# Expert routing split into an early and a late token range, with an early TensorE warm-up and reordered start-up work

A Trainium2 kernel in raw Bass, reviewed for correctness before it was run.

## The reference

~~~python
import numpy as np
import jax
import jax.numpy as jnp
def _softmax(x, axis=-1):
    return jax.nn.softmax(x, axis=axis)
def _gelu(x):
    return jax.nn.gelu(x, approximate=True)
def _silu(x):
    return jax.nn.silu(x)
def _sigmoid(x):
    return jax.nn.sigmoid(x)
def _layernorm(x, axis=-1, eps=1e-05):
    m = jnp.mean(x, axis=axis, keepdims=True)
    v = jnp.var(x, axis=axis, keepdims=True)
    return (x - m) / jnp.sqrt(v + eps)
def _scatter_add(tgt, idx, src, axis=0):
    return tgt.at[idx].add(src)
def _segment_sum(src, seg, n):
    return jax.ops.segment_sum(src, seg, n)
kernel_name = 'mk_flamingo_gated_d1_seqx_r4_dd8f09'
def setup_inputs(seed: int=0):
    np.random.seed(seed)
    _w = jnp.asarray
    def _rec_inputs():
        import jax
        import jax.numpy as jnp
        _rk = jax.random.key(seed)
        x = 7.22e-05 + 1 * jax.random.normal(jax.random.fold_in(_rk, 1), (8, 256, 256), jnp.float32)
        _lenS = 256 - jax.random.randint(jax.random.fold_in(_rk, 7), (8,), 0, max(1, 256 // 4) + 1, jnp.int32)
        _lenS2 = 120 - jax.random.randint(jax.random.fold_in(_rk, 8), (8,), 0, max(1, 120 // 4) + 1, jnp.int32)
        _ctx_1024P = jax.random.normal(jax.random.fold_in(_rk, 11), (8, 16, 256), jnp.float32)
        _ctx_1024c = jax.random.dirichlet(jax.random.fold_in(_rk, 511), 0.3 * jnp.ones((16,), jnp.float32), (8, 120))
        _ctx_1024t = jnp.einsum('bsk,bkd->bsd', _ctx_1024c, _ctx_1024P)
        _ctx_1024t = _ctx_1024t * jax.lax.rsqrt(jnp.mean(jnp.square(_ctx_1024t)) + 1e-12) * 0.953939
        ctx_1024 = 4.13588e-05 + 0.999923 * (_ctx_1024t + 0.3 * jax.random.normal(jax.random.fold_in(_rk, 611), (8, 120, 256), jnp.float32))
        _g = jax.random.normal(jax.random.fold_in(_rk, 9001), (2, 1), jnp.float32)
        _g = jnp.sign(_g) * jnp.maximum(jnp.abs(_g), 1.0) + (_g == 0) * 1.0
        g_xattn = _g[0]
        g_ffn = _g[1]
        return (x, ctx_1024, g_xattn, g_ffn)
    x, ctx_1024, g_xattn, g_ffn = _rec_inputs()
    def _L0_xattn_setup():
        import jax, jax.numpy as jnp
        import numpy as np
        Q_HEADS, KV_HEADS, DIMS = (16, 4, 256)
        HEAD_DIM = DIMS // Q_HEADS
        GROUPS = Q_HEADS // KV_HEADS
        ROPE_BASE = 10000.0
        def rope(x):
            s, d = (x.shape[-2], x.shape[-1])
            inv_freq = 1.0 / ROPE_BASE ** (jnp.arange(0, d, 2, dtype=jnp.float32) / d)
            ang = jnp.arange(s, dtype=jnp.float32)[:, None] * inv_freq[None, :]
            cos, sin = (jnp.cos(ang), jnp.sin(ang))
            x1, x2 = (x[..., 0::2], x[..., 1::2])
            out = jnp.stack([x1 * cos - x2 * sin, x1 * sin + x2 * cos], axis=-1)
            return out.reshape(x.shape).astype(x.dtype)
        key = jax.random.key(seed)
        k1, k2, k3, k4, k5, k6 = jax.random.split(key, 6)
        B, S, E = (4, 512, 256)
        q = jax.random.normal(k1, (B, S, E), dtype=jnp.float32)
        kv = jax.random.normal(k2, (B, S, E), dtype=jnp.float32)
        sc = 1.0 / np.sqrt(E)
        Wq = jax.random.normal(k3, (E, Q_HEADS, HEAD_DIM), dtype=jnp.float32) * sc
        Wk = jax.random.normal(k4, (E, KV_HEADS, HEAD_DIM), dtype=jnp.float32) * sc
        Wv = jax.random.normal(k5, (E, KV_HEADS, HEAD_DIM), dtype=jnp.float32) * sc
        Wo = jax.random.normal(k6, (HEAD_DIM, E), dtype=jnp.float32) / np.sqrt(HEAD_DIM)
        return {'q': q, 'kv': kv, 'Wq': Wq, 'Wk': Wk, 'Wv': Wv, 'Wo': Wo}
    _L0_xattn_all = _L0_xattn_setup()
    _L0_xattn_in = {k: v for k, v in _L0_xattn_all.items() if k in ('Wq', 'Wk', 'Wv', 'Wo')}
    del _L0_xattn_all
    def _L0_ffn_setup():
        import jax, jax.numpy as jnp
        import numpy as np
        TOP_K = 2
        key = jax.random.key(seed)
        k1, k2, k3, k4 = jax.random.split(key, 4)
        B, S, H, I, E = (2, 512, 256, 1024, 8)
        return {'hidden_states': jax.random.normal(k1, (B, S, H), jnp.float32), 'gate_w': jax.random.normal(k2, (E, H), jnp.float32) * 0.02, 'gate_up_proj': jax.random.normal(k3, (E, 2 * I, H), jnp.float32) * 0.02, 'down_proj': jax.random.normal(k4, (E, H, I), jnp.float32) * 0.02}
    _L0_ffn_all = _L0_ffn_setup()
    _L0_ffn_in = {k: v for k, v in _L0_ffn_all.items() if k in ('gate_w', 'gate_up_proj', 'down_proj')}
    del _L0_ffn_all
    return {'x': x, 'ctx_1024': ctx_1024, 'g_xattn': g_xattn, 'g_ffn': g_ffn, 'L0_xattn_Wq': _L0_xattn_in['Wq'], 'L0_xattn_Wk': _L0_xattn_in['Wk'], 'L0_xattn_Wv': _L0_xattn_in['Wv'], 'L0_xattn_Wo': _L0_xattn_in['Wo'], 'L0_ffn_gate_w': _L0_ffn_in['gate_w'], 'L0_ffn_gate_up_proj': _L0_ffn_in['gate_up_proj'], 'L0_ffn_down_proj': _L0_ffn_in['down_proj']}
def reference(x, ctx_1024, g_xattn, g_ffn, L0_xattn_Wq, L0_xattn_Wk, L0_xattn_Wv, L0_xattn_Wo, L0_ffn_gate_w, L0_ffn_gate_up_proj, L0_ffn_down_proj):
    import jax
    import jax.numpy as jnp
    def _L0_xattn_ref(q, kv, Wq, Wk, Wv, Wo):
        import jax, jax.numpy as jnp
        import numpy as np
        Q_HEADS, KV_HEADS, DIMS = (16, 4, 256)
        HEAD_DIM = DIMS // Q_HEADS
        GROUPS = Q_HEADS // KV_HEADS
        ROPE_BASE = 10000.0
        def rope(x):
            s, d = (x.shape[-2], x.shape[-1])
            inv_freq = 1.0 / ROPE_BASE ** (jnp.arange(0, d, 2, dtype=jnp.float32) / d)
            ang = jnp.arange(s, dtype=jnp.float32)[:, None] * inv_freq[None, :]
            cos, sin = (jnp.cos(ang), jnp.sin(ang))
            x1, x2 = (x[..., 0::2], x[..., 1::2])
            out = jnp.stack([x1 * cos - x2 * sin, x1 * sin + x2 * cos], axis=-1)
            return out.reshape(x.shape).astype(x.dtype)
        B, S, E = q.shape
        qh = jnp.einsum('bse,ehd->bshd', q, Wq)
        kh = jnp.einsum('bse,ehd->bshd', kv, Wk)
        vh = jnp.einsum('bse,ehd->bshd', kv, Wv)
        qh = qh.reshape(B, S, KV_HEADS, GROUPS, HEAD_DIM).transpose(0, 3, 2, 1, 4)
        kh = kh.transpose(0, 2, 1, 3)
        vh = vh.transpose(0, 2, 1, 3)
        qh = rope(qh)
        kh = rope(kh)
        scores = jnp.einsum('bghsd,bhad->bhsa', qh, kh)
        attn = jax.nn.softmax(scores / HEAD_DIM ** 0.5, axis=-1)
        out = jnp.einsum('bhsa,bhad->bhsd', attn, vh)
        out = out.mean(axis=1)
        return out @ Wo
    def _L0_ffn_ref(hidden_states, gate_w, gate_up_proj, down_proj):
        import jax, jax.numpy as jnp
        import numpy as np
        TOP_K = 2
        B, S, H = hidden_states.shape
        E = gate_w.shape[0]
        x = hidden_states.reshape(-1, H)
        T = x.shape[0]
        probs = jax.nn.softmax(x @ gate_w.T, axis=-1)
        w, idx = jax.lax.top_k(probs, TOP_K)
        w = w / jnp.sum(w, axis=-1, keepdims=True)
        combine = jnp.zeros((T, E), x.dtype).at[jnp.arange(T)[:, None], idx].add(w)
        def step(acc, inputs):
            gup, dn, ce = inputs
            g, u = jnp.split(x @ gup.T, 2, axis=-1)
            acc = acc + ce[:, None] * (jax.nn.silu(g) * u @ dn.T)
            return (acc, None)
        out, _ = jax.lax.scan(step, jnp.zeros_like(x), (gate_up_proj, down_proj, combine.T))
        return out.reshape(B, S, H)
    x = x + jnp.tanh(g_xattn[0]) * _L0_xattn_ref(_layernorm(x, axis=-1), ctx_1024, L0_xattn_Wq, L0_xattn_Wk, L0_xattn_Wv, L0_xattn_Wo)
    x = x + jnp.tanh(g_ffn[0]) * _L0_ffn_ref(_layernorm(x, axis=-1), L0_ffn_gate_w, L0_ffn_gate_up_proj, L0_ffn_down_proj)
    return x
_drawn_inputs = setup_inputs
def setup_inputs(seed=0):
    import zlib
    import numpy as np
    out = dict(_drawn_inputs(seed))
    spreads = {}
    factors = {'L0_ffn_gate_w': 8.211}
    for name, (base, spread) in spreads.items():
        noise = np.random.default_rng([zlib.crc32(name.encode()), seed]).standard_normal(out[name].shape)
        drawn = base * np.exp(spread * noise) if base else spread * noise
        out[name] = jnp.asarray(drawn.astype(out[name].dtype))
    for name, factor in factors.items():
        out[name] = (out[name] * factor).astype(out[name].dtype)
    return out
~~~

## The kernel before

This version passed the check below.

Parts that the change does not touch are left out, as marked.

~~~python
from contextlib import ExitStack
import numpy as np
import concourse.bass as bass
from concourse import mybir
F32 = mybir.dt.float32
F32R = mybir.dt.float32r
BF16 = mybir.dt.bfloat16
I32 = mybir.dt.int32
ALU = mybir.AluOpType
ACT = mybir.ActivationFunctionType
AX = mybir.AxisListType
P = 128
B, S, D = 8, 256, 256
A = 120
KVH, GROUPS, HD = 4, 4, 16
E, I = 8, 1024
T = B * S
NT = T // P
TB = S // P
KC = D // P
HR = 2 * HD
EPS = 1e-5
NBLK = (2 * T + E * (P - 1)) // P
NCOL = NBLK + 3
FULL = 2 * T // P
XW = D + E
PAIRS = (FULL - 1) // 2
HALF = I // 2
JH = HALF // P
GU = KC * 2 * I
DN = (I // P) * D
RING = 4
CODES = 8 * (E - 2) + 7
PIECE = GU // 2
assert DN == PIECE
CONSTS = {}
# ... lines 37 to 44 left out
NCONST = _const_columns()
KPART = 2 * KC * P + KC * KVH * HD + KC * E + 2
NSMALL = KPART + KC * GROUPS * P
def build_program(nc, x_d, ctx_d, small_d, wo_d, gu_d, dn_d, const_d, out_d):
    xn2_d = nc.dram_tensor("xn2_scratch", (T + P, XW), F32, kind="Internal").ap()
    ctx = ExitStack()
    with ctx:
        def sb(name, shape, dt=F32):
            return ctx.enter_context(nc.sbuf_tensor(name, shape, dt))
        def sem(name):
            return ctx.enter_context(nc.semaphore(name))
# ... lines 56 to 134 left out
        bank = [ctx.enter_context(nc.psum_tensor(f"bank{i}", [P, 512], F32)) for i in range(8)]
# ... lines 136 to 176 left out
        def dn_part(where, part, col, n):
            flat = dn[:, :, :, :].rearrange("p s q n -> p (s q n)")
            return flat[:, bass.ds(where * (2 * DN) + (part * DN + col), n)]
        def piece_of(where, part, p):
            return gu_part(where, part, p * PIECE, PIECE) if p < 2 else dn_part(where, part, 0, DN)
        @block.sync
        def _(sp):
            HB = 4 * A
# ... lines 185 to 187 left out
            sp.dma_start(x[:, 0:TB, :], x_v[:, 0:TB, :]).then_inc(x_in[0], 16)
            sp.dma_start(const[:, :], const_d).then_inc(const_in, 16)
            sp.dma_start(raw_wq, small_d[:, KPART:NSMALL].rearrange("p (c g n) -> p c g n", c=KC, g=GROUPS))\
              .then_inc(wq_in, 16)
# ... lines 192 to 195 left out
            def load_piece(q):
                e, p = divmod(q, 3)
                if e >= 1:
                    sp.wait_ge(w_lo, q - 2)
                src = gu_d[e][:, p * PIECE:(p + 1) * PIECE] if p < 2 else dn_d[e]
                sp.dma_start(wraw[:, p * PIECE:(p + 1) * PIECE], src).then_inc(w_in[p], 16)
            for q in range(3):
                load_piece(q)
# ... lines 204 to 213 left out
                sp.dma_start(xn2_v[:, TB * b:TB * b + TB, :], xn2[:, :, :]).then_inc(xn2_out, 16)
                if 1 <= b <= 3:
                    load_piece(b + 2)
            sp.wait_ge(wdense_ready, 1)
            sp.dma_start(xn2_d[0:T, D:XW].rearrange("(t p) e -> p t e", p=P), wdense[:, :, :]).then_inc(wdense_out, 16)
            for q in range(6, 3 * E):
                load_piece(q)
            sp.wait_ge(out_init, 16 * B)
            sp.wait_ge(zero_out, 16)
            sp.wait_ge(all_landed, 1)
        @block.gpsimd
        def _(pool):
            nc.gpsimd.memset(zrow, 0.0).then_inc(zrow_ready, 1)
            nc.gpsimd.memset(ones_bf[:, :], 1.0).then_inc(pool_step, 1)
            nc.gpsimd.memset(expo[:, :], -0.5).then_inc(zrow_ready, 1)
            pool.sem_inc(y_free, RING)
            def split_low(e, p):
                pool.wait_ge(w_hi, 3 * e + (p + 1))
                where = e & 1
                nc.gpsimd.tensor_tensor(piece_of(where, 1, p), wraw[:, p * PIECE:(p + 1) * PIECE],
                                        piece_of(where, 0, p), ALU.subtract).then_inc(w_lo, 1)
            n_step = [1]
            def rsqrt(done, b, var, out, sig):
                pool.wait_ge(done, TB * (b + 1))
                n_step[0] += 1
                tmp = vareps[:, n_step[0] % 2, :]
                nc.gpsimd.tensor_scalar(tmp, var[:, TB * b:TB * b + TB, 1], EPS, None, ALU.add).then_inc(pool_step, 1)
                pool.wait_ge(pool_step, n_step[0])
                nc.gpsimd.tensor_tensor(out[:, TB * b:TB * b + TB], tmp, expo[:, 0:1].broadcast_to([P, TB]),
                                        ALU.pow).then_inc(sig, 1)
                pool.wait_ge(sig, b + 1)
            def spread_keys(b):
# ... lines 246 to 248 left out
                mask = c("headmask").rearrange("p (h a) -> p h a", h=KVH)
                nc.gpsimd.tensor_tensor(kbd[:, b % 2, :, :],
                                        krot[:, b, :].rearrange("p (o a) -> p o a", o=1).broadcast_to([P, KVH, A]),
                                        mask, ALU.mult).then_inc(kbd_ready, 1)
            pool.wait_ge(zrow_ready, 2)
            rsqrt(moments1, 0, mv, rstd, rstd_ready)
            pool.wait_ge(const_in, 16)
            spread_keys(0)
            rsqrt(moments1, 1, mv, rstd, rstd_ready)
# ... lines 258 to 271 left out
            for m in range(8):
                t, k = NT - 4 + m // 2, m % 2
                nc.gpsimd.tensor_scalar(oh_pool[:, m, :], c("iota"), slot_f[:, 1, k * NT + t:k * NT + t + 1], None,
                                        ALU.is_equal).then_inc(onehot_pool, 1)
            def gather(g, r):
                nc.gpsimd.tensor_copy(idx_g[:, :], idx[:, bass.ds(g, 1)]).then_inc(idx_g_ready, 1)
                pool.wait_ge(idx_g_ready, g + 1)
                pool.sem_inc(index_settled, 1)
                nc.gpsimd.indirect_dma_start(
                    out=xg_flat[:, r * XW:(r + 1) * XW], out_offset=None, in_=xn2_d,
                    in_offset=bass.IndirectOffsetOnAxis(ap=idx_g[:, :], axis=0)).then_inc(x_gathered, 16)
            def scatter(n, r):
                pool.wait_ge(y_out, n + 1)
                nc.gpsimd.tensor_copy(idx_s[:, :], idx[:, bass.ds(n, 1)]).then_inc(idx_s_ready, 1)
                pool.wait_ge(idx_s_ready, n + 1)
                pool.sem_inc(index_settled, 1)
                nc.gpsimd.indirect_dma_start(
                    out=out_d, out_offset=bass.IndirectOffsetOnAxis(ap=idx_s[:, :], axis=0),
                    in_=y[:, r, :], in_offset=None, compute_op=ALU.add).then_inc(y_added, 16)
            def middle_piece(s):
                v = pool.value_load(tab[0:1, 1, bass.ds(s, 1)], min_val=0, max_val=CODES)
# ... lines 293 to 321 left out
            SURE = (FULL - 1) // RING
# ... lines 323 to 331 left out
            ROUNDS = (NBLK - 1) // RING
# ... lines 333 to 337 left out
            pool.wait_ge(x_gathered, 16 * (last + RING))
            pool.wait_ge(y_added, 16 * (last + 1))
            pool.sem_inc(all_landed, 1)
        @block.scalar
        def _(act):
            act.wait_ge(wkv_in, 16)
            nc.scalar.activation(tg[:, :], gates, ACT.Tanh).then_inc(tanh_ready, 1)
            def split_high(e, p):
                act.wait_ge(w_in[p], (e + 1) * 16)
                where = e & 1
                nc.scalar.activation(piece_of(where, 0, p), wraw[:, p * PIECE:(p + 1) * PIECE],
                                     ACT.Copy).then_inc(w_hi, 1)
            def copy_xnT(b):
                act.wait_ge(xnT_psum, b + 1)
                if b >= 1:
                    act.wait_ge(q_psum, b)
                nc.scalar.activation(xnT[:, :, :].rearrange("p c s -> p (c s)"), bank[0][:, :],
                                     ACT.Copy).then_inc(xnT_ready, 1)
            def exponentials(b, j):
                act.wait_ge(negmax_ready, TB * b + j + 1)
                if b >= 1:
                    act.wait_ge(pT_psum, 2 * b)
                for hh in range(KVH):
                    nc.scalar.activation(probs[:, j, hh, :], bank[2 + j][:, hh * A:(hh + 1) * A], ACT.Exp,
                                         bias=negmax[:, j, hh:hh + 1], scale=HD ** -0.5,
                                         accum_out=den[:, j, hh:hh + 1]).then_inc(exp_done, 1)
            copy_xnT(0)
            for t in range(B + 2):
                if t + 1 < B and t >= 1:
                    copy_xnT(t + 1)
                if t < B:
                    exponentials(t, 0)
                if 1 <= t <= B:
                    b = t - 1
                    act.wait_ge(o_psum, b + 1)
                    if b >= 1:
                        act.wait_ge(att_psum, b)
                    nc.scalar.activation(oT[:, :], bank[6][0:HD, 0:S], ACT.Copy).then_inc(oT_ready, 1)
                if t < B:
                    exponentials(t, 1)
                if t == 0:
                    copy_xnT(1)
                if t >= 2:
                    b = t - 2
                    act.wait_ge(xn2T_psum, b + 1)
                    if b >= 1:
                        act.wait_ge(lg_psum, b)
                    else:
                        act.wait_ge(zero_out, 16)
                        act.wait_ge(zero_xn2, 16)
# ... lines 388 to 393 left out
                if t < B:
                    act.wait_ge(pT_psum, 2 * t + 1)
                    if t >= 1:
                        act.wait_ge(o_psum, t)
                    nc.scalar.activation(probsT[:, 0:2, :].rearrange("a h s -> a (h s)"), bank[4][0:A, :],
                                         ACT.Copy).then_inc(pT_act, 1)
                    act.wait_ge(pT_psum, 2 * t + 2)
                    nc.scalar.activation(probsT[:, 2:4, :].rearrange("a h s -> a (h s)"), bank[5][0:A, :],
                                         ACT.Copy).then_inc(pT_dve, 1)
                if 1 <= t <= 4:
                    split_high(*divmod(t - 1, 3))
            split_high(1, 1)
            act.wait_ge(shifted, 1)
            nc.scalar.activation(rexp[:, :, :], rb[:, :, :], ACT.Exp).then_inc(rexp_ready, 1)
            split_high(1, 2)
            act.wait_ge(oh_block, 1)
            oh = rcmp.rearrange("p (k t s) -> p k t s", k=2, t=NT)
            t0 = CONSTS["token1"][0]
            for t in range(NT):
                nc.scalar.activation(marked[:, :, t, :], oh[:, :, t, :], ACT.Copy,
                                     scale=const[:, t0 + t:t0 + t + 1]).then_inc(marked_ready, 1)
            def stage(s):
                act.wait_ge(x_gathered, 16 * (s + 1))
                nc.scalar.activation(weights[:, bass.ds((s & 7) * E, E)],
                                     xg_flat[:, bass.ds((s & (RING - 1)) * XW + D, E)], ACT.Copy)\
                  .then_inc(weights_kept, 1)
# ... lines 420 to 458 left out
            stage(1)
            step(0, 0, first=True)
            act.wait_ge(tables_ready, 1)
            with act.Fori(0, PAIRS) as i:
# ... lines 463 to 474 left out
            h_high(last, 1)
        @block.tensor
        def _(pe):
            wka_v, wkb_v, wv_v, gw_v = (w.rearrange("p (c n) -> p c n", c=KC) for w in (wka, wkb, wv, gw))
            def project_keys(g):
                pe.wait_ge(ctx_in[g], 16)
                for n, w in enumerate((wka_v, wkb_v)):
                    for k in range(KC):
                        mm = nc.tensor.matmul(bank[2 + 2 * g + n][:, 0:4 * A], w[:, k, :],
                                              ctxT[:, k, 4 * A * g:4 * A * (g + 1)], start=(k == 0), stop=(k == KC - 1))
                mm.then_inc(k_psum, 1)
            def project_values():
                for b in range(B):
                    for k in range(KC):
                        mm = nc.tensor.matmul(bank[7][0:A, b * 64:(b + 1) * 64], ctxT[:, k, b * A:(b + 1) * A],
                                              wv_v[:, k, :], start=(k == 0), stop=(k == KC - 1))
                mm.then_inc(v_psum, 1)
            pe.wait_ge(wkv_in, 16)
            project_keys(0)
            pe.wait_ge(const_in, 16)
            def transpose_xn(b):
                pe.wait_ge(xn_ready, TB * (b + 1))
                if b >= 4:
                    pe.wait_ge(xn2T_ready, b - 3)
                for j in range(TB):
                    for k in range(KC):
                        mm = nc.tensor.transpose(bank[0][:, k * S + j * P:k * S + (j + 1) * P],
                                                 xn[:, b % 2, j, k * P:(k + 1) * P], ident)
                mm.then_inc(xnT_psum, 1)
            def project_q(b):
# ... lines 505 to 507 left out
                for k in range(KC):
                    mm = nc.tensor.matmul(bank[1][:, 0:S], raw_wq[:, k, 0, :], xnT[:, k, :],
                                          start=(k == 0), stop=(k == KC - 1))
                mm.then_inc(q_psum, 1)
            def stay_warm(n):
                for _ in range(n):
                    nc.tensor.matmul(bank[3][:, :], ident, const[:, 0:512], start=True, stop=True)
            transpose_xn(0)
            pe.wait_ge(wq_summed, 1)
            project_q(0)
            for t in range(B + 3):
                if t < B:
# ... lines 520 to 523 left out
                    for j in range(TB):
                        nc.tensor.matmul(bank[2 + j][:, 0:KVH * A], qrot[:, j * P:(j + 1) * P],
                                         kbd[:, t % 2, :, :].rearrange("p h a -> p (h a)"),
                                         start=True, stop=True).then_inc(s_psum, 1)
                if t == 0:
                    project_keys(1)
# ... lines 530 to 535 left out
                if 1 <= t <= B:
# ... lines 537 to 540 left out
                    if b >= 3:
                        pe.wait_ge(lg_ready, b - 2)
                    for hh in range(KVH):
                        mm = nc.tensor.matmul(bank[6][0:HD, 0:S], v[:, b * 64 + hh * HD:b * 64 + (hh + 1) * HD],
# ... lines 545 to 548 left out
                if 1 <= t <= B:
                    b = t - 1
                    pe.wait_ge(oT_ready, b + 1)
                    if b == 0:
                        pe.wait_ge(wo_in, 16)
                    else:
                        pe.wait_ge(x2_ready, TB * b)
                    for j in range(TB):
                        mm = nc.tensor.matmul(bank[7][:, j * D:(j + 1) * D], oT[:, j * P:(j + 1) * P], wo[:, :],
                                              start=True, stop=True)
                    mm.then_inc(att_psum, 1)
                if t == B + 1:
# ... lines 561 to 563 left out
                if t >= 3:
                    b = t - 3
                    pe.wait_ge(xn2T_ready, b + 1)
                    if b >= 1:
                        pe.wait_ge(lg_ready, b)
                    for j in range(TB):
                        for k in range(KC):
                            mm = nc.tensor.matmul(bank[6][:, S + j * E:S + (j + 1) * E],
                                                  xn2T[:, k, j * P:(j + 1) * P], gw_v[:, k, :],
                                                  start=(k == 0), stop=(k == KC - 1))
                    mm.then_inc(lg_psum, 1)
                if 2 <= t < B + 2:
# ... lines 576 to 579 left out
                    for j in range(TB):
                        for k in range(KC):
                            mm = nc.tensor.transpose(bank[0][:, k * S + j * P:k * S + (j + 1) * P],
                                                     xn2[:, j, k * P:(k + 1) * P], ident)
                    mm.then_inc(xn2T_psum, 1)
                if t < B:
                    pe.wait_ge(probs_ready, TB * (t + 1))
                    if t == 0:
                        pe.wait_ge(krot_ready, 2)
                    else:
                        pe.wait_ge(pT_act, t)
                        pe.wait_ge(pT_dve, t)
                    for g in range(2):
                        for hh in range(2):
                            for j in range(TB):
                                mm = nc.tensor.transpose(bank[4 + g][0:A, hh * S + j * P:hh * S + (j + 1) * P],
                                                         probs[:, j, 2 * g + hh, :], ident)
                        mm.then_inc(pT_psum, 1)
            stay_warm(4)
            pe.wait_ge(chosen_ready, 4)
            pe.wait_ge(pool_step, 1)
            flat = chosen[:, :, :].rearrange("p t e -> p (t e)")
            nc.tensor.matmul(bank[0][:, 0:(NT + 1) * E], before_bf[:, :], flat, start=True, stop=False)
            for t in range(NT):
                n = NT - t
                mm = nc.tensor.matmul(bank[0][:, (t + 1) * E:(NT + 1) * E], ones_bf[:, :],
                                      chosen[:, t:t + 1, :].broadcast_to([P, n, E]), start=False, stop=(t == NT - 1))
            mm.then_inc(rank_psum, 1)
            stay_warm(6)
            for m in range(2 * NT):
                t, k = m // 2, m % 2
                pe.wait_ge(marked_ready, t + 1)
                if t < NT - 4:
                    pe.wait_ge(onehot_ready, t // 4 + 1)
                    row = oh_dve[:, (t // 4 % 2) * 8 + k * 4 + t % 4, :]
                else:
                    pe.wait_ge(onehot_pool, m - (2 * NT - 8) + 1)
                    row = oh_pool[:, m - (2 * NT - 8), :]
                nc.tensor.matmul(bank[1][0:NCOL, 0:P], marked[:, k, t, :], row, start=(m == 0),
                                 stop=(m == 2 * NT - 1)).then_inc(onehot_used, 1)
            pe.wait_ge(slotT_ready, 1)
            nc.tensor.transpose(bank[2][:, 0:NCOL], slotT, ident[0:NCOL, 0:NCOL]).then_inc(slots_psum, 1)
            def transpose_x(s):
                pe.wait_ge(x_staged, s + 1)
                if not isinstance(s, int) or s >= 1:
                    pe.wait_ge(xT_split, s)
                for k in range(KC):
                    mm = nc.tensor.transpose(bank[7][:, k * P:(k + 1) * P], xs[:, k * P:(k + 1) * P], ident)
                mm.then_inc(xT_made, 1)
            def expand(s, par, hf, e):
# ... lines 630 to 635 left out
                for k in range(KC):
                    for xp, wp in ((0, 0), (0, 1), (1, 0)):
                        for n, col in ((0, hf * HALF), (1, I + hf * HALF)):
                            mm = nc.tensor.matmul(bank[2 * hf + n][:, :], xT[:, par, xp, k, :],
                                                  gu_part(where, wp, k * 2 * I + col, HALF),
                                                  start=(k == 0 and xp == 0 and wp == 0), stop=(k == KC - 1 and xp == 1))
                mm.then_inc(gu_made, 1)
            def transpose_h(s, hf):
# ... lines 644 to 646 left out
                for j in range(JH):
                    mm = nc.tensor.transpose(bank[4 + hf][:, j * P:(j + 1) * P], h[:, hf, j * P:(j + 1) * P], ident)
                mm.then_inc(hT_made, 1)
            def contract(s, hf, e):
# ... lines 651 to 679 left out
            pe.wait_ge(experts_ready, 1)
            step(0, 0, first=True)
            pe.wait_ge(tables_ready, 1)
            with pe.Fori(0, PAIRS) as i:
# ... lines 684 to 700 left out
        def _(dve):
            V = nc.vector
# ... lines 703 to 713 left out
                    V.bn_aggr(into[:, t, :], stats[:, t, :]).then_inc(sig, 1)
            def settle():
                dve.wait_ge(dve_step, n_step[0])
            def normalise(b):
                dve.wait_ge(rstd_ready, b + 1)
                dve.wait_ge(moments1, TB * (b + 1))
                if b >= 2:
                    dve.wait_ge(xnT_psum, b - 1)
                for j in range(TB):
                    t = TB * b + j
                    V.tensor_scalar(xn[:, b % 2, j, :], x[:, t, :], mv[:, t, 0:1], rstd[:, t:t + 1],
                                    ALU.subtract, ALU.mult).then_inc(xn_ready, 1)
            dve.wait_ge(x_in[0], 16)
            moments(0, mv, moments1)
            def rope_keys(g):
                dve.wait_ge(k_psum, g + 1)
                kr = krot[:, 4 * g:4 * g + 4, :]
                both = lambda n: c(n).rearrange("p (o a) -> p o a", o=1).broadcast_to([P, 4, A])
                V.tensor_tensor(kr, bank[2 + 2 * g][:, 0:4 * A].rearrange("p (b a) -> p b a", b=4), both("kcos"),
                                ALU.mult).then_inc(dve_step, 1)
                V.tensor_tensor(ktmp, bank[3 + 2 * g][:, 0:4 * A].rearrange("p (b a) -> p b a", b=4),
                                both("ksin"), ALU.mult).then_inc(dve_step, 1)
                n_step[0] += 2
                settle()
                V.tensor_tensor(kr, kr, ktmp, ALU.add).then_inc(krot_ready, 1)
            normalise(0)
            dve.wait_ge(wq_in, 16)
            link(V.tensor_tensor(wq, wq, raw_wq[:, :, 1, :], ALU.add))
            link(V.tensor_tensor(wq, wq, raw_wq[:, :, 2, :], ALU.add))
            V.tensor_tensor(wq, wq, raw_wq[:, :, 3, :], ALU.add).then_inc(wq_summed, 1)
            dve.wait_ge(const_in, 16)
            rope_keys(0)
            def normalise2(b):
                dve.wait_ge(rstd2_ready, b + 1)
                dve.wait_ge(moments2, TB * (b + 1))
                if b >= 1:
                    dve.wait_ge(xn2T_psum, b)
                    dve.wait_ge(xn2_out, 16 * b)
                for j in range(TB):
                    t = TB * b + j
                    V.tensor_scalar(xn2[:, j, :], x[:, t, :], mv2[:, t, 0:1], rstd2[:, t:t + 1],
                                    ALU.subtract, ALU.mult).then_inc(xn2_ready, 1)
            def rotate_q(b):
                dve.wait_ge(q_psum, b + 1)
                if b >= 1:
                    dve.wait_ge(s_psum, TB * b)
                V.tensor_tensor(qrot[:, :], bank[1][:, 0:S], c("rope"), ALU.mult).then_inc(qrot_ready, 1)
            def normalise_probs(b, j):
                dve.wait_ge(exp_done, KVH * (TB * b + j + 1))
                link(V.reciprocal(den[:, j, :], den[:, j, :]))
                V.tensor_tensor(probs[:, j, :, :], probs[:, j, :, :],
                                den[:, j, :].rearrange("p (h o) -> p h o", o=1).broadcast_to([P, KVH, A]),
                                ALU.mult).then_inc(probs_ready, 1)
            rotate_q(0)
            dve.wait_ge(x_in[1], 16)
            moments(1, mv, moments1)
            for t in range(B + 3):
                if t < B:
                    for j in range(TB):
                        dve.wait_ge(s_psum, TB * t + j + 1)
                        link(V.tensor_reduce(negmax[:, j, :],
                                             bank[2 + j][:, 0:KVH * A].rearrange("p (h a) -> p h a", h=KVH),
                                             AX.X, ALU.max))
                        V.tensor_scalar(negmax[:, j, :], negmax[:, j, :], -(HD ** -0.5), None,
                                        ALU.mult).then_inc(negmax_ready, 1)
                if t == 0:
                    normalise(1)
                    dve.wait_ge(x_in[2], 16)
                    moments(2, mv, moments1)
                    normalise_probs(0, 0)
                    normalise_probs(0, 1)
                    dve.wait_ge(krot_ready, 1)
                    rope_keys(1)
                if 2 <= t < B + 2:
                    normalise2(t - 2)
                if t + 2 < B:
                    normalise(t + 2)
                if t + 1 < B:
                    rotate_q(t + 1)
                if 1 <= t < B:
                    normalise_probs(t, 0)
                    normalise_probs(t, 1)
                if 1 <= t <= B:
                    b = t - 1
                    dve.wait_ge(att_psum, b + 1)
                    for j in range(TB):
                        tt = TB * b + j
                        V.scalar_tensor_tensor(out=x[:, tt, :], in0=bank[7][:, j * D:(j + 1) * D], scalar=tg[:, 0:1],
                                               in1=x[:, tt, :], op0=ALU.mult, op1=ALU.add).then_inc(x2_ready, 1)
                if 1 <= t <= B:
                    dve.wait_ge(x2_ready, TB * t)
                    moments(t - 1, mv2, moments2)
                if t + 3 < B:
                    dve.wait_ge(x_in[t + 3], 16)
                    moments(t + 3, mv, moments1)
                if t == 0:
                    link(V.tensor_copy(before_bf[:, :], c("before")))
                    V.memset(chosen[:, NT:NT + 1, :], 0.0).then_inc(chosen_ready, 1)
                    dve.wait_ge(tanh_ready, 1)
                    link(V.tensor_scalar(tg[:, 0:1], tg[:, 0:1], 1.0 / KVH, None, ALU.mult))
                if t >= 3:
                    b = t - 3
                    dve.wait_ge(lg_psum, b + 1)
                    V.tensor_copy(logits[:, TB * b:TB * b + TB, :].rearrange("p t e -> p (t e)"),
                                  bank[6][:, S:S + TB * E]).then_inc(lg_ready, 1)
            dve.wait_ge(lg_ready, B)
            per_tile = lambda ap: ap.rearrange("p (t o) -> p t o", o=1).broadcast_to([P, NT, E])
            per_expert = lambda ap: ap.rearrange("p (o e) -> p o e", o=1).broadcast_to([P, NT, E])
            link(V.tensor_reduce(pscore[:, :], logits[:, :, :], AX.X, ALU.max))
            V.tensor_tensor(rb[:, :, :], logits[:, :, :], per_tile(pscore[:, :]), ALU.subtract).then_inc(shifted, 1)
            dve.wait_ge(rexp_ready, 1)
            for k in range(2):
                src = rexp if k == 0 else ra
                link(V.tensor_reduce(pmax[:, k, :], src[:, :, :], AX.X, ALU.max))
                link(V.tensor_tensor(rb[:, :, :], src[:, :, :], per_tile(pmax[:, k, :]), ALU.is_equal))
                link(V.tensor_tensor(rb[:, :, :], rb[:, :, :], per_expert(c("prio")), ALU.mult))
                link(V.tensor_reduce(pscore[:, :], rb[:, :, :], AX.X, ALU.max))
                link(V.tensor_tensor(pick[:, k, :, :], rb[:, :, :], per_tile(pscore[:, :]), ALU.is_equal))
                if k == 0:
                    link(V.scalar_tensor_tensor(out=ra[:, :, :], in0=pick[:, 0, :, :], scalar=-4.0,
                                                in1=rexp[:, :, :], op0=ALU.mult, op1=ALU.add))
            V.tensor_tensor(chosen[:, 0:NT, :], pick[:, 0, :, :], pick[:, 1, :, :], ALU.add).then_inc(chosen_ready, 3)
            link(V.tensor_tensor(pscore[:, :], pmax[:, 0, :], pmax[:, 1, :], ALU.add))
            link(V.reciprocal(pscore[:, :], pscore[:, :]))
            link(V.tensor_scalar(pscore[:, :], pscore[:, :], tg[:, 1:2], None, ALU.mult))
            dve.wait_ge(chosen_ready, 4)
            link(V.tensor_tensor(wdense[:, :, :], rexp[:, :, :], chosen[:, 0:NT, :], ALU.mult))
            V.tensor_tensor(wdense[:, :, :], wdense[:, :, :], per_tile(pscore[:, :]), ALU.mult).then_inc(wdense_ready, 1)
            dve.wait_ge(rank_psum, 1)
            NS = T // P
            cmp_ = rcmp[:, 0:E * NS].rearrange("p (e n) -> p e n", e=E)
            link(V.tensor_tensor(cmp_, bank[0][:, NT * E:(NT + 1) * E].rearrange("p (e o) -> p e o", o=1)
                                 .broadcast_to([P, E, NS]),
                                 c("steps").rearrange("p (o n) -> p o n", o=1).broadcast_to([P, E, NS]), ALU.is_gt))
            link(V.tensor_reduce(nblk[:, :], cmp_, AX.X, ALU.add))
            cum = rcmp[:, 0:E * E].rearrange("p (e n) -> p e n", e=E)
            link(V.tensor_tensor(cum, c("upto").rearrange("p (e n) -> p e n", e=E),
                                 nblk[:, :].rearrange("p (o e) -> p o e", o=1).broadcast_to([P, E, E]), ALU.mult))
            link(V.tensor_reduce(startblk[:, :], cum, AX.X, ALU.add))
            link(V.scalar_tensor_tensor(out=slotpos[:, :, :], in0=per_expert(startblk[:, :]), scalar=float(P),
                                        in1=bank[0][:, 0:NT * E].rearrange("p (t e) -> p t e", e=E),
                                        op0=ALU.mult, op1=ALU.add))
            link(V.tensor_tensor(prod, pick, slotpos[:, :, :].rearrange("p (o t) e -> p o t e", o=1)
                                 .broadcast_to([P, 2, NT, E]), ALU.mult))
            link(V.tensor_reduce(rank[:, :], prod.rearrange("p k t e -> p (k t) e"), AX.X, ALU.add))
            link(V.tensor_copy(rank_i[:, 0, :], rank[:, :]))
            V.tensor_scalar(rank_i[:, 1, :], rank_i[:, 0, :], P - 1, None, ALU.bitwise_and).then_inc(dve_step, 1)
# ... lines 861 to 864 left out
            V.tensor_tensor(rcmp.rearrange("p (n s) -> p n s", n=2 * NT),
                            slot_f[:, 0, :].rearrange("p (n o) -> p n o", o=1).broadcast_to([P, 2 * NT, NCOL]),
                            c("blocks").rearrange("p (o s) -> p o s", o=1).broadcast_to([P, 2 * NT, NCOL]),
                            ALU.is_equal).then_inc(oh_block, 1)
            dve.wait_ge(row_ready, 1)
            rows_of = slot_f[:, 1, :].rearrange("p (k t) -> p k t", k=2)
            for g in range((NT - 4) // 4):
                if g >= 2:
                    dve.wait_ge(onehot_used, 8 * (g - 1))
                V.tensor_tensor(oh_dve[:, 8 * (g % 2):8 * (g % 2) + 8, :].rearrange("p (k t) q -> p k t q", k=2),
                                c("iota").rearrange("p (o r q) -> p o r q", o=1, r=1).broadcast_to([P, 2, 4, P]),
                                rows_of[:, :, 4 * g:4 * g + 4].rearrange("p k (t o) -> p k t o", o=1)
                                .broadcast_to([P, 2, 4, P]), ALU.is_equal).then_inc(onehot_ready, 1)
            all_blocks = c("blocks").rearrange("p (s o) -> p s o", o=1).broadcast_to([P, NCOL, E])
            for_blocks = lambda ap: ap.rearrange("p (o e) -> p o e", o=1).broadcast_to([P, NCOL, E])
            link(V.tensor_tensor(endblk[:, :], startblk[:, :], nblk[:, :], ALU.add))
            link(V.tensor_tensor(by_block, for_blocks(endblk[:, :]), all_blocks, ALU.is_le))
            link(V.tensor_reduce(tabf[:, 0, :], by_block, AX.X, ALU.add))
            V.tensor_scalar(tab[:, 0, :], tabf[:, 0, :], float(E - 1), None, ALU.min).then_inc(experts_ready, 1)
            dve.wait_ge(onehot_used, 2 * NT)
            V.tensor_copy(slotT, bank[1][0:NCOL, 0:P]).then_inc(slotT_ready, 1)
            dve.wait_ge(slots_psum, 1)
            link(V.tensor_scalar(empty, bank[2][:, 0:NCOL], 0.0, c("spare"), ALU.is_equal, ALU.mult))
            V.scalar_tensor_tensor(out=idx[:, :], in0=empty, scalar=-1.0, in1=bank[2][:, 0:NCOL],
                                   op0=ALU.add, op1=ALU.add).then_inc(idx_ready, 1)
            link(V.tensor_scalar(last_block[:, :], endblk[:, E - 1:E], -1.0, None, ALU.add))
            link(V.tensor_scalar(tab[:, 3, :], c("blocks"), endblk[:, E - 1:E], None, ALU.is_lt))
# ... lines 892 to 905 left out
            link(V.tensor_copy(tab[:, 1, :], tabf[:, 2, :]))
            V.tensor_tensor(tab[:, 2, :], tabf[:, 1, :], tabf[:, 2, :], ALU.add).then_inc(tables_ready, 1)
            def x_low(s, par):
                dve.wait_ge(xT_hi, s + 1)
                V.tensor_tensor(xT[:, par, 1, :, :].rearrange("p c t -> p (c t)"), bank[7][:, 0:D],
                                xT[:, par, 0, :, :].rearrange("p c t -> p (c t)"), ALU.subtract).then_inc(xT_split, 1)
            def product(s, hf):
                dve.wait_ge(silu_made, 2 * s + hf + 1)
                if not isinstance(s, int) or s >= 1:
                    dve.wait_ge(hT_made, 2 * s + hf - 1)
                V.tensor_tensor(h[:, hf, :], silu[:, hf, :], bank[2 * hf + 1][:, :], ALU.mult).then_inc(h_made, 1)
            def h_low(s, hf):
                dve.wait_ge(hT_hi, 2 * s + hf + 1)
                V.tensor_tensor(hT[:, hf, 1, :], bank[4 + hf][:, :], hT[:, hf, 0, :], ALU.subtract)\
                 .then_inc(hT_split, 1)
            def weigh(s, last=False):
# ... lines 922 to 929 left out
                V.tensor_scalar(out, bank[6][:, 0:D], weights[:, bass.ds((s & 7) * E + e, 1)],
                                None, ALU.mult).then_inc(y_out, 1)
            def step(s, par, first=False):
                product(s, 0)
# ... lines 934 to 987 left out
def kernel(**inputs):
# ... lines 989 to 1017 left out
    aps = [nc.dram_tensor(f"in_{k}", a.shape, mybir.dt.from_np(a.dtype), kind="ExternalInput").ap() for k, a in arrays.items()]
    out = nc.dram_tensor("out", (T + P, D), F32, kind="ExternalOutput").ap()
# ... lines 1020 to 1023 left out
~~~

## The change

The top-2 choice for the first five batches moves into the attention loop, where VectorE and ScalarE have slack, so that only the last three batches remain to be routed after the loop. `choose_first`, `choose_second` and `exp_logits` do the old work on a range of token tiles, with `EARLY` as the split. At start-up, GpSimd fills `ones_bf` first so that TensorE can run ten throwaway matmuls while the first loads are in flight. VectorE also rotates the first keys before it sums the query weights.

~~~diff
--- before.py
+++ after.py
@@ -222,10 +222,10 @@
             sp.wait_ge(zero_out, 16)
             sp.wait_ge(all_landed, 1)
         @block.gpsimd
         def _(pool):
+            nc.gpsimd.memset(ones_bf[:, :], 1.0).then_inc(pool_step, 1)
             nc.gpsimd.memset(zrow, 0.0).then_inc(zrow_ready, 1)
-            nc.gpsimd.memset(ones_bf[:, :], 1.0).then_inc(pool_step, 1)
             nc.gpsimd.memset(expo[:, :], -0.5).then_inc(zrow_ready, 1)
             pool.sem_inc(y_free, RING)
             def split_low(e, p):
                 pool.wait_ge(w_hi, 3 * e + (p + 1))
@@ -346,8 +346,12 @@
                 act.wait_ge(w_in[p], (e + 1) * 16)
                 where = e & 1
                 nc.scalar.activation(piece_of(where, 0, p), wraw[:, p * PIECE:(p + 1) * PIECE],
                                      ACT.Copy).then_inc(w_hi, 1)
+            EARLY = TB * (B - 3)
+            def exp_logits(t0, t1, n):
+                act.wait_ge(shifted, n)
+                nc.scalar.activation(rexp[:, t0:t1, :], rb[:, t0:t1, :], ACT.Exp).then_inc(rexp_ready, 1)
             def copy_xnT(b):
                 act.wait_ge(xnT_psum, b + 1)
                 if b >= 1:
                     act.wait_ge(q_psum, b)
@@ -366,8 +370,10 @@
                 if t + 1 < B and t >= 1:
                     copy_xnT(t + 1)
                 if t < B:
                     exponentials(t, 0)
+                if t == B:
+                    exp_logits(0, EARLY, 1)
                 if 1 <= t <= B:
                     b = t - 1
                     act.wait_ge(o_psum, b + 1)
                     if b >= 1:
@@ -402,10 +408,9 @@
                                          ACT.Copy).then_inc(pT_dve, 1)
                 if 1 <= t <= 4:
                     split_high(*divmod(t - 1, 3))
             split_high(1, 1)
-            act.wait_ge(shifted, 1)
-            nc.scalar.activation(rexp[:, :, :], rb[:, :, :], ACT.Exp).then_inc(rexp_ready, 1)
+            exp_logits(EARLY, NT, 2)
             split_high(1, 2)
             act.wait_ge(oh_block, 1)
             oh = rcmp.rearrange("p (k t s) -> p k t s", k=2, t=NT)
             t0 = CONSTS["token1"][0]
@@ -488,8 +493,11 @@
                     for k in range(KC):
                         mm = nc.tensor.matmul(bank[7][0:A, b * 64:(b + 1) * 64], ctxT[:, k, b * A:(b + 1) * A],
                                               wv_v[:, k, :], start=(k == 0), stop=(k == KC - 1))
                 mm.then_inc(v_psum, 1)
+            pe.wait_ge(pool_step, 1)
+            for _ in range(10):
+                nc.tensor.matmul(bank[0][:, :], ones_bf[:, :], ones_bf[:, 0:1].broadcast_to([P, 512]), start=True, stop=True)
             pe.wait_ge(wkv_in, 16)
             project_keys(0)
             pe.wait_ge(const_in, 16)
             def transpose_xn(b):
@@ -595,9 +603,9 @@
                                 mm = nc.tensor.transpose(bank[4 + g][0:A, hh * S + j * P:hh * S + (j + 1) * P],
                                                          probs[:, j, 2 * g + hh, :], ident)
                         mm.then_inc(pT_psum, 1)
             stay_warm(4)
-            pe.wait_ge(chosen_ready, 4)
+            pe.wait_ge(chosen_ready, 3)
             pe.wait_ge(pool_step, 1)
             flat = chosen[:, :, :].rearrange("p t e -> p (t e)")
             nc.tensor.matmul(bank[0][:, 0:(NT + 1) * E], before_bf[:, :], flat, start=True, stop=False)
             for t in range(NT):
@@ -722,8 +730,31 @@
                 for j in range(TB):
                     t = TB * b + j
                     V.tensor_scalar(xn[:, b % 2, j, :], x[:, t, :], mv[:, t, 0:1], rstd[:, t:t + 1],
                                     ALU.subtract, ALU.mult).then_inc(xn_ready, 1)
+            def per_tile(ap):
+                return ap.rearrange("p (t o) -> p t o", o=1).broadcast_to([P, ap.shape[-1], E])
+            def per_expert(ap, n=NT):
+                return ap.rearrange("p (o e) -> p o e", o=1).broadcast_to([P, n, E])
+            def largest(k, t0, t1, src):
+                link(V.tensor_reduce(pmax[:, k, t0:t1], src[:, t0:t1, :], AX.X, ALU.max))
+                link(V.tensor_tensor(rb[:, t0:t1, :], src[:, t0:t1, :], per_tile(pmax[:, k, t0:t1]), ALU.is_equal))
+                link(V.tensor_tensor(rb[:, t0:t1, :], rb[:, t0:t1, :], per_expert(c("prio"), t1 - t0), ALU.mult))
+                link(V.tensor_reduce(pscore[:, t0:t1], rb[:, t0:t1, :], AX.X, ALU.max))
+                link(V.tensor_tensor(pick[:, k, t0:t1, :], rb[:, t0:t1, :], per_tile(pscore[:, t0:t1]), ALU.is_equal))
+            def choose_first(t0, t1, n):
+                link(V.tensor_reduce(pscore[:, t0:t1], logits[:, t0:t1, :], AX.X, ALU.max))
+                V.tensor_tensor(rb[:, t0:t1, :], logits[:, t0:t1, :], per_tile(pscore[:, t0:t1]),
+                                ALU.subtract).then_inc(shifted, 1)
+                dve.wait_ge(rexp_ready, n)
+                largest(0, t0, t1, rexp)
+            def choose_second(t0, t1):
+                link(V.scalar_tensor_tensor(out=ra[:, t0:t1, :], in0=pick[:, 0, t0:t1, :], scalar=-4.0,
+                                            in1=rexp[:, t0:t1, :], op0=ALU.mult, op1=ALU.add))
+                largest(1, t0, t1, ra)
+                V.tensor_tensor(chosen[:, t0:t1, :], pick[:, 0, t0:t1, :], pick[:, 1, t0:t1, :],
+                                ALU.add).then_inc(chosen_ready, 1)
+            EARLY = TB * (B - 3)
             dve.wait_ge(x_in[0], 16)
             moments(0, mv, moments1)
             def rope_keys(g):
                 dve.wait_ge(k_psum, g + 1)
@@ -736,14 +767,14 @@
                 n_step[0] += 2
                 settle()
                 V.tensor_tensor(kr, kr, ktmp, ALU.add).then_inc(krot_ready, 1)
             normalise(0)
+            dve.wait_ge(const_in, 16)
+            rope_keys(0)
             dve.wait_ge(wq_in, 16)
             link(V.tensor_tensor(wq, wq, raw_wq[:, :, 1, :], ALU.add))
             link(V.tensor_tensor(wq, wq, raw_wq[:, :, 2, :], ALU.add))
             V.tensor_tensor(wq, wq, raw_wq[:, :, 3, :], ALU.add).then_inc(wq_summed, 1)
-            dve.wait_ge(const_in, 16)
-            rope_keys(0)
             def normalise2(b):
                 dve.wait_ge(rstd2_ready, b + 1)
                 dve.wait_ge(moments2, TB * (b + 1))
                 if b >= 1:
@@ -785,8 +816,13 @@
                     dve.wait_ge(krot_ready, 1)
                     rope_keys(1)
                 if 2 <= t < B + 2:
                     normalise2(t - 2)
+                if t == B:
+                    dve.wait_ge(lg_ready, B - 3)
+                    choose_first(0, EARLY, 1)
+                if t == B + 1:
+                    choose_second(0, EARLY)
                 if t + 2 < B:
                     normalise(t + 2)
                 if t + 1 < B:
                     rotate_q(t + 1)
@@ -815,29 +851,14 @@
                     b = t - 3
                     dve.wait_ge(lg_psum, b + 1)
                     V.tensor_copy(logits[:, TB * b:TB * b + TB, :].rearrange("p t e -> p (t e)"),
                                   bank[6][:, S:S + TB * E]).then_inc(lg_ready, 1)
-            dve.wait_ge(lg_ready, B)
-            per_tile = lambda ap: ap.rearrange("p (t o) -> p t o", o=1).broadcast_to([P, NT, E])
-            per_expert = lambda ap: ap.rearrange("p (o e) -> p o e", o=1).broadcast_to([P, NT, E])
-            link(V.tensor_reduce(pscore[:, :], logits[:, :, :], AX.X, ALU.max))
-            V.tensor_tensor(rb[:, :, :], logits[:, :, :], per_tile(pscore[:, :]), ALU.subtract).then_inc(shifted, 1)
-            dve.wait_ge(rexp_ready, 1)
-            for k in range(2):
-                src = rexp if k == 0 else ra
-                link(V.tensor_reduce(pmax[:, k, :], src[:, :, :], AX.X, ALU.max))
-                link(V.tensor_tensor(rb[:, :, :], src[:, :, :], per_tile(pmax[:, k, :]), ALU.is_equal))
-                link(V.tensor_tensor(rb[:, :, :], rb[:, :, :], per_expert(c("prio")), ALU.mult))
-                link(V.tensor_reduce(pscore[:, :], rb[:, :, :], AX.X, ALU.max))
-                link(V.tensor_tensor(pick[:, k, :, :], rb[:, :, :], per_tile(pscore[:, :]), ALU.is_equal))
-                if k == 0:
-                    link(V.scalar_tensor_tensor(out=ra[:, :, :], in0=pick[:, 0, :, :], scalar=-4.0,
-                                                in1=rexp[:, :, :], op0=ALU.mult, op1=ALU.add))
-            V.tensor_tensor(chosen[:, 0:NT, :], pick[:, 0, :, :], pick[:, 1, :, :], ALU.add).then_inc(chosen_ready, 3)
+            choose_first(EARLY, NT, 2)
+            choose_second(EARLY, NT)
             link(V.tensor_tensor(pscore[:, :], pmax[:, 0, :], pmax[:, 1, :], ALU.add))
             link(V.reciprocal(pscore[:, :], pscore[:, :]))
             link(V.tensor_scalar(pscore[:, :], pscore[:, :], tg[:, 1:2], None, ALU.mult))
-            dve.wait_ge(chosen_ready, 4)
+            dve.wait_ge(chosen_ready, 3)
             link(V.tensor_tensor(wdense[:, :, :], rexp[:, :, :], chosen[:, 0:NT, :], ALU.mult))
             V.tensor_tensor(wdense[:, :, :], wdense[:, :, :], per_tile(pscore[:, :]), ALU.mult).then_inc(wdense_ready, 1)
             dve.wait_ge(rank_psum, 1)
             NS = T // P
~~~

## The check

The check is the build for the chip, then a run in the instruction-level simulator with its race detector on. The run must end, and the outputs must be finite and agree with the reference within bounds. The ways it can end:

A. it passes
B. a data race: two accesses to the same memory (SBUF, PSUM or DRAM) that nothing orders, a PSUM bank conflict among them
C. a semaphore race: a wait that different increments can meet, or an increment or clear that is not ordered with a wait and can change what the wait sees
D. deadlock or hang: instructions wait on each other for ever, whether the build finds the cycle, the simulator stops, or the run times out
E. NaN or inf turns up in an output or on the way
F. wrong values: finite, but they differ from the reference by more than the check allows
G. a read of memory that was never written or still holds another tile's data, or an access out of bounds
H. the build refuses the kernel: no space, an operand or instruction that the hardware rules do not allow, or a check of the builder such as low-precision accumulation
I. the chip stops the program with an error

## The review, before the run

**Sizes.** B = 8, TB = 2 and NT = 16, so `EARLY = TB * (B - 3)` is 10 tiles, or batches 0 to 4. The loop runs t = 0 to 10. Batch b's logits are copied at the end of trip t = b + 3.

**Early half, logits.** Batch 4 is copied at t = 7, which brings `lg_ready` to 5. At t = 8 `dve.wait_ge(lg_ready, B - 3)` waits for 5, so tiles 0 to 9 are ordered before `choose_first(0, EARLY, 1)`. Safe.

**Early half, deadlock.** ScalarE at t = 8 stops at `act.wait_ge(shifted, n)` before its `oT` copy. VectorE must therefore reach `choose_first` without ScalarE's t = 8 work.
- `normalise2(6)` needs `xn2T_psum` 6, which TensorE gives at t = 7.
- It also needs `moments2` 14, which VectorE gives at t = 7, plus `rstd2_ready` 7 and `xn2_out` 96, which follow from earlier trips.
- ScalarE's t = 7 copies need TensorE's t = 7 work only.

No cycle found.

**`rb` and `rexp`.** VectorE writes `rb`, ScalarE reads it after `shifted`, and VectorE overwrites it only after `dve.wait_ge(rexp_ready, n)`. Counts 1 and 2 match the two calls. The ranges 0:10 and 10:16 are disjoint. Safe.

**`pick`, `ra`, `pmax`, `pscore`.** Every step in `largest` is a `link`, which counts and waits. The early `pick` write follows `rexp_ready` 1, hence ScalarE's t = 7 `pT_psum` waits. The allocation of `pick` is not shown, so an overlay is a small residual risk.

**`chosen_ready`.** The memset gives 1 and each `choose_second` gives 1, total 3. Both waits now ask for 3. Safe.

**Warm-up.** `pool_step` reaches 1 from the `ones_bf` memset, now issued first. Bank 0 is next written by TensorE itself in `transpose_xn(0)`, and ScalarE reads it only after `xnT_psum`. The [P, 512] fp32 output fills one bank. `rsqrt` still waits from 2 upward. Safe.

**`rope_keys(0)` moved up.** It waits for `const_in` and `k_psum`. TensorE gives `k_psum` without `wq_summed`, so no cycle. `dve_step` is counted in program order. An overlay of `ktmp` on `raw_wq` cannot be excluded from the visible lines.

**Late half, logits: least trusted.** The old code had `dve.wait_ge(lg_ready, B)` between the loop and the first reduction. The new code goes straight to `choose_first(EARLY, NT, 2)`, and neither that helper nor the code before it replaces the wait. Its first instruction is `V.tensor_reduce(pscore[:, t0:t1], logits[:, t0:t1, :], ...)` on tiles 10 to 15.

Ordering per batch:
- Batch 5, copied at t = 8, is covered: TensorE waits `lg_ready` 6 before giving the `lg_psum` 7 that VectorE waits for.
- Batch 6, copied at t = 9, is covered the same way through `lg_ready` 7 and `lg_psum` 8.
- Batch 7, tiles 14 and 15, is copied at t = 10 by the last instruction of the loop. It brings `lg_ready` to 8, and nothing waits for 8 before the reduction.

`link` cannot help here, because its wait comes after the instruction handed to it. The first later wait, on the reduction's own `dve_step`, comes after the read.

Both instructions are on VectorE, but program order is not enough. The Trainium skill's VectorE page ("VectorE: DVE Perf Modes") says the pipeline drain does not make a same-engine read-after-write safe and reports stale reads. The kernel follows that rule elsewhere: `dve.wait_ge(x2_ready, TB * t)` before `moments`, `dve.wait_ge(moments1, ...)` in `normalise`, and `link` on each chained step. A race detector that demands those waits should report this write and read of `logits[:, 14:16, :]`. The following `rb` subtraction is covered only indirectly, through the reduction's completion.

**Numerics.** The per-tile arithmetic is unchanged, and each operation is per token. No value problem if ordering held.

A 9%, B 84%, C 2%, D 2%, E 0.5%, F 1%, G 0.5%, H 1%, I 0%.

Forecast: B.

## The result

The version failed with a data race.

~~~text
RaceCondition: Single-core race (core 0)
READ(logits) without proper synchronization with prior op WRITE(logits) which is DVE instruction #218, but this READ is only synchronized with DVE instructions through #217.
Prior Instruction I-6984 : DVE TensorCopy wait:S[lg_psum]>=8 out=[dt.float32@logits_set+112:[[128, 128], [1, 16]]] in=[dt.float32@bank6_set+256:[[512, 128], [1, 16]]]  update:S[lg_ready]++1
Current Instruction I-6985 : DVE TensorReduce out=[dt.float32@pscore_set+10:[[16, 128], [1, 6]]] in=[dt.float32@logits_set+80:[[128, 128], [8, 6], [1, 8]]] op=AluOpType.max axis=AxisListType.X  update:S[dve_step]++1
~~~

## The repair

A later version passed the same check. Against the failing version:

~~~diff
--- before.py
+++ after.py
@@ -846,18 +846,19 @@
                     link(V.tensor_copy(before_bf[:, :], c("before")))
                     V.memset(chosen[:, NT:NT + 1, :], 0.0).then_inc(chosen_ready, 1)
                     dve.wait_ge(tanh_ready, 1)
                     link(V.tensor_scalar(tg[:, 0:1], tg[:, 0:1], 1.0 / KVH, None, ALU.mult))
                 if t >= 3:
                     b = t - 3
                     dve.wait_ge(lg_psum, b + 1)
                     V.tensor_copy(logits[:, TB * b:TB * b + TB, :].rearrange("p t e -> p (t e)"),
                                   bank[6][:, S:S + TB * E]).then_inc(lg_ready, 1)
+            dve.wait_ge(lg_ready, B)
             choose_first(EARLY, NT, 2)
             choose_second(EARLY, NT)
             link(V.tensor_tensor(pscore[:, :], pmax[:, 0, :], pmax[:, 1, :], ALU.add))
             link(V.reciprocal(pscore[:, :], pscore[:, :]))
             link(V.tensor_scalar(pscore[:, :], pscore[:, :], tg[:, 1:2], None, ALU.mult))
             dve.wait_ge(chosen_ready, 3)
             link(V.tensor_tensor(wdense[:, :, :], rexp[:, :, :], chosen[:, 0:NT, :], ALU.mult))
             V.tensor_tensor(wdense[:, :, :], wdense[:, :, :], per_tile(pscore[:, :]), ALU.mult).then_inc(wdense_ready, 1)
             dve.wait_ge(rank_psum, 1)
~~~

## Why

**The fault.** The change deletes `dve.wait_ge(lg_ready, B)`, which stood between the attention loop and the routing code. It puts `choose_first(EARLY, NT, 2)` directly after the loop. The early half has its own wait, `dve.wait_ge(lg_ready, B - 3)`. The late half has none, either at the call or inside the helper.

**The two accesses.** In the tool's offsets each tile of `logits` takes E = 8 columns.
- The prior write goes to `logits_set+112`, 16 elements. 112 / 8 = 14, so these are tiles 14 and 15, batch 7. It waits for `S[lg_psum]>=8`, which is `b + 1` for b = 7, so it is the copy of trip t = 10, the last one.
- The current read starts at `logits_set+80`. 80 / 8 = 10 = `EARLY`, and it covers 6 tiles, 10 to 15. Its output is `pscore_set+10`. This is the first reduction of `choose_first(EARLY, NT, 2)`.

They overlap in columns 112 to 127. The reduction carries no wait in the tool's print. Its only semaphore action is `S[dve_step]++1`, which is issued at its end and cannot order its own read.

**Why through #217 and not #218.** TensorE runs `pe.wait_ge(lg_ready, b)` with b = 7 before it raises `lg_psum` to 8, and VectorE waits for that 8 before the last copy. So VectorE learns that seven copies, batches 0 to 6, are finished. At t = 10 the only VectorE instruction is batch 7's copy. The one before it in code order is batch 6's copy, the last instruction of t = 9. If the tool numbers instructions in that order, #217 is batch 6's copy and #218 is batch 7's. Batch 7's copy raises `lg_ready` to 8, and nothing waits for 8 before the read.

**The repair.** It adds one line, `dve.wait_ge(lg_ready, B)`, before `choose_first(EARLY, NT, 2)`. The copies of trips t = 3 to 10 each add one, so 8 is reached only when all of them have completed. This is a true cure: the read now waits for the write's own completion. It cannot block for good, because all eight increments come from instructions issued earlier on the same queue. It also covers the subtraction that reads `logits` after the reduction.

**What is not at fault.** The later version passed the same check with every other part of the change in place:
- the early half and its `EARLY` split;
- the ten warm-up matmuls into bank 0;
- the new order of the `ones_bf` and `zrow` memsets;
- the earlier `rope_keys(0)`;
- the lowered `chosen_ready` counts.

**Not settled.** Only one race was reported. Whether the checker would also have named the subtraction, had only the reduction been ordered, is not run. What values the failing version would have produced is also not shown.

## On a chip

It may do harm: the Trainium skill's VectorE page ("VectorE: DVE Perf Modes") reports stale reads on trn2 when a VectorE instruction reads the tail of what the previous one wrote, with no semaphore between them. By the code, a stale maximum for tiles 14 and 15 would shift `rexp` wrongly, and the `scalar=-4.0` that removes the first choice is sure to work only while `rexp` stays small, so a token could choose the same expert twice. No chip run is shown, and the reduction reads 32 elements before it reaches column 112, so whether the stale window would be hit is not known.

## The review in hindsight

The review was right in letter, buffer, instruction pair and tile range. The deciding step was to look for the replacement of a deleted wait: "neither that helper nor the code before it replaces the wait".

It then counted batch by batch which copies were already ordered through TensorE, found batch 5 covered by `lg_ready` 6 and `lg_psum` 7 and batch 6 by `lg_ready` 7 and `lg_psum` 8, and was left with "nothing waits for 8 before the reduction". That is the same boundary the tool draws between #217 and #218.

It also closed the tempting excuse that both instructions sit on one in-order queue, and noted that `link` waits only after the instruction handed to it. The tool's print of the reduction, with an update of `dve_step` and no wait, agrees. Nothing in the run contradicts its other findings; the parts it called safe stayed in the version that passed.

## What to carry to other kernels

When straight-line code is split into ranged helpers, list every wait that stood before the old code and find its successor before each new call, not only before the first one. Program order on VectorE does not order a read after the previous instruction's write; a wait or an explicit drain must cover the write's completion. A wait that goes round through another engine may cover all but the last trip of a loop, so compare the highest count waited for with the highest count raised.
